# A change to a kernel

A Trainium2 kernel in raw Bass for eight cores. Each change is traced through the code before it is run; then its result is given, and at the end why.

## The inputs

From the reference program:

~~~python
kernel_name = 'mk_seq_preln_d1_jaxref_1024_db268a'
def setup_inputs(seed: int = 0):
    np.random.seed(seed)
    _w = jnp.asarray
    def _L0_attn_setup():
        import jax, jax.numpy as jnp
        import numpy as np
        NUM_HEADS = 1
        LN_EPS = 1e-05
        key = jax.random.key(seed)
        ks = jax.random.split(key, 4)
        B, L, D = (8, 4096, 1024)
        x = jax.random.normal(ks[0], (B, L, D), dtype=jnp.float32)
        qkv_w = jax.random.normal(ks[1], (3 * D, D), dtype=jnp.float32) * np.float32(np.sqrt(1.0 / D))
        qkv_b = jnp.zeros((3 * D,), dtype=jnp.float32)
        proj_w = jax.random.normal(ks[2], (D, D), dtype=jnp.float32) * np.float32(np.sqrt(1.0 / D))
        proj_b = jnp.zeros((D,), dtype=jnp.float32)
        return {'x': x, 'norm_w': jnp.ones((D,), dtype=jnp.float32), 'norm_b': jnp.zeros((D,), dtype=jnp.float32), 'qkv_w': qkv_w, 'qkv_b': qkv_b, 'proj_w': proj_w, 'proj_b': proj_b}
    _L0_attn_in = _L0_attn_setup()
    def _L0_ffn_setup():
        import jax, jax.numpy as jnp
        import numpy as np
        MANT_BITS = 8
        _PWL_X = jnp.linspace(-4.0, 4.0, 33, dtype=jnp.float32)
        _PWL_Y = 0.5 * _PWL_X * (1.0 + jax.lax.erf(_PWL_X / jnp.sqrt(jnp.float32(2.0))))
        def float2fix(x, mantissa_bits):
            s = jnp.float32(2.0 ** mantissa_bits)
            q = jnp.round(x * s) / s
            return x + jax.lax.stop_gradient(q - x)
        def pwlin_gelu_basic(x, mantissa_bits_in, mantissa_bits_out):
            xq = float2fix(x, mantissa_bits_in)
            y = jnp.interp(xq, _PWL_X, _PWL_Y)
            y = jnp.where(xq > 4.0, xq, jnp.where(xq < -4.0, jnp.float32(0.0), y))
            return float2fix(y, mantissa_bits_out)
        key = jax.random.key(seed)
        k_x, k_w1, k_b1, k_w2, k_b2 = jax.random.split(key, 5)
        dim, ff_dim = (1024, 4096)
        B, S = (32, 512)
        sc1 = 1.0 / np.sqrt(dim)
        sc2 = 1.0 / np.sqrt(ff_dim)
        return {'x': jax.random.normal(k_x, (B, S, dim), dtype=jnp.float32), 'w1': jax.random.uniform(k_w1, (dim, ff_dim), jnp.float32, -sc1, sc1), 'b1': jax.random.uniform(k_b1, (ff_dim,), jnp.float32, -sc1, sc1), 'w2': jax.random.uniform(k_w2, (ff_dim, dim), jnp.float32, -sc2, sc2), 'b2': jax.random.uniform(k_b2, (dim,), jnp.float32, -sc2, sc2)}
    _L0_ffn_in = _L0_ffn_setup()
    _d = {
        "L0_attn_x": _L0_attn_in["x"],
        "L0_attn_norm_w": _L0_attn_in["norm_w"],
        "L0_attn_norm_b": _L0_attn_in["norm_b"],
        "L0_attn_qkv_w": _L0_attn_in["qkv_w"],
        "L0_attn_qkv_b": _L0_attn_in["qkv_b"],
        "L0_attn_proj_w": _L0_attn_in["proj_w"],
        "L0_attn_proj_b": _L0_attn_in["proj_b"],
        "L0_ffn_w1": _L0_ffn_in["w1"],
        "L0_ffn_b1": _L0_ffn_in["b1"],
        "L0_ffn_w2": _L0_ffn_in["w2"],
        "L0_ffn_b2": _L0_ffn_in["b2"],
    }
    _x0 = _d["L0_attn_x"]
    _d["L0_attn_x"] = jax.random.normal(jax.random.fold_in(jax.random.key(seed), 1), (16, 2048, 1024), dtype=_x0.dtype)
    del _x0
    return _d
~~~

## The kernel

This version passes the check below. Parts that the changes do not touch are left out, as marked.

~~~python
import contextlib
import numpy as np
import ml_dtypes
import concourse.bass as bass
import concourse.mybir as mybir
from concourse.bass_utils import run_bass_kernel_spmd
F32 = mybir.dt.float32
BF16 = mybir.dt.bfloat16
I32 = mybir.dt.int32
AF = mybir.ActivationFunctionType
ALU = mybir.AluOpType
AX = mybir.AxisListType
T = 4096
TB = 2048
NB = 16
D = 1024
FF = 4096
NF = 32
LAG = 5
LAG0 = 8
N_TOKENS = [[24], [25, 26], [27], [28, 29], [30], [31], [], [], []]
NX = 4
NE = 5
RB_SLOT = [8, 4]
WQ_SLOTS = [10, 11, 12, 13]
HALF_SLOTS = [g for g in range(2, 16) if g not in WQ_SLOTS]
N_HALVES = len(HALF_SLOTS)
SCALE = float(np.float32(1.0) / np.float32(np.sqrt(np.float32(2048.0))))
EPS = 1e-5
BASE = 1152
CAP = 229344
OFF_Z = BASE
OFF_WQ = OFF_Z + 32768
OFF_WK = OFF_WQ + 16384
OFF_P = OFF_WK + 16384
OFF_GW = OFF_P + 16384
OFF_WV = OFF_GW + 16384
OFF_TM = OFF_WV + 16384
OFF_ZT = OFF_TM + 16384
OFF_N = OFF_ZT + 32768
OFF_EZ = OFF_N + 16384
OFF_RING = OFF_EZ + 4096
OFF_RB = OFF_RING + 6 * 4096
OFF_NW = OFF_RB + 4096
OFF_ROWS = OFF_NW + 4096
OFF_BVR = OFF_ROWS + 4096
OFF_SMALL = OFF_BVR + 2048
DTB = {F32: 4, BF16: 2, I32: 4}
LO = [0, 1, 2, 3]
HI = [4, 5, 6, 7]
XB = [LO, HI]
YB = [HI, LO]
G_GROUPS = [(0, 512, 1024, 0, 0), (1, 640, 1024, 1, 0), (7, 896, 1024, 1, 384), (2, 768, 1024, 2, 0),
            (6, 768, 1024, 2, 256), (3, 896, 1024, 3, 0), (5, 640, 1024, 3, 128), (3, 384, 896, 4, 0),
            (2, 256, 768, 5, 0), (4, 512, 1024, 6, 0), (1, 128, 640, 7, 0), (0, 0, 512, 8, 0)]
G_BANK = [[0, 1, 2, 3, 6, 5, 7, 4, 0], [2, 3, 1, 2, 3, 0, 1, 2, 3]]
G_ORDER = [0, 1, 2, 3, 4, 5, 6, 9, 7, 8, 10, 11]
G_SLOTS = [[0], [1, 2], [3, 4], [5, 6], [7], [8], [9], [10], [11]]
OUT0_SLOTS = {0: [0, 1], 1: [2], 2: [3], 3: [4], 4: [5], 6: [6], 7: [7], 8: [8]}
TR_PLACE = {7: (1, 0), 6: (2, 0), 5: (3, 0), 4: (0, 0), 3: (0, 512), 2: (3, 640), 1: (2, 768)}
RING_UNITS = ([("T", 0, k) for k in range(8)] + [("X", 1, t) for t in range(16)]
# ... lines 62 to 65 left out
UNIT = {unit: u for u, unit in enumerate(RING_UNITS)}
def score_pair(b, qt):
    return (XB[b] if qt % 4 < 2 else YB[b])[2 * (qt % 2)]
def n_bank(b, s):
    return [4, 5, 6, 7, 2, 3][s % 6] if b == 1 else s % 8
def n_slot(b, i):
    if b == 1:
        return i if i < 4 else i + 1
    return i if i < 8 else i + 2
def n_tile_of(b, s):
    return s if s < RB_SLOT[b] else s - 2 + b
def h_bank(n):
    if n < NE:
        return n % 2
    return 4 + (n % 4 if n < 32 else 2 * (n % 2))
def build_program():
    nc = bass.Bass("TRN2", target_bir_lowering=False, dynamic_dma_scratch_size=1024)
    def din(name, shape, dtype=F32):
        return nc.dram_tensor(name, shape, dtype, kind="ExternalInput").ap()
# ... lines 85 to 101 left out
    ys = nc.dram_tensor("ys", [T, D], F32, kind="ExternalOutput").ap()
    mscr = nc.dram_tensor("mscr", [2, TB], F32, kind="Internal").ap()
    rbscr = nc.dram_tensor("rbscr", [2, D], F32, kind="Internal").ap()
    z2scr = nc.dram_tensor("z2scr", [T, D], BF16, kind="Internal").ap()
    x1scr = nc.dram_tensor("x1scr", [T, D], F32, kind="Internal").ap()
    with contextlib.ExitStack() as stack:
        E = stack.enter_context
        def sb(name, shape, dtype, off):
            need = DTB[dtype]
            for s_ in shape[1:]:
                need *= s_
            assert off + need <= CAP, (name, off, need)
            return nc.alloc_sbuf_tensor_at(name, list(shape), dtype, offset=off)
        Z = sb("Z", [128, 16, 1024], BF16, OFF_Z)
# ... lines 116 to 122 left out
        mm_ = sb("mm_", [128, 8, 1024], BF16, OFF_TM)
        xo = [sb(f"xo{i}", [128, 1024], F32, OFF_TM + 4096 * i) for i in range(4)]
        zt = sb("zt", [128, 8, 2048], BF16, OFF_ZT)
        nn = sb("nn", [128, 8, 1024], BF16, OFF_N)
# ... lines 127 to 134 left out
        xin = [sb(f"xin{i}", [128, 1024], F32, xin_off[i]) for i in range(16)]
        rbb = sb("rbb", [128, 1024], F32, OFF_RB)
        b2b = sb("b2b", [128, 1024], F32, OFF_RB)
        nwb = sb("nwb", [128, 1024], F32, OFF_NW)
# ... lines 139 to 161 left out
        def kb_of(n):
            return kbe[n % 2] if n < NE else kb[(n - NE) % 3]
        def ga_of(n):
            return gae[n % 2] if n < NE else ga[(n - NE) % 3]
        def gb_of(n):
            return gbe[n % 2] if n < NE else gb[(n - NE) % 3]
        def rbits_of(n):
            return rbe[n % 2] if n < NE else rbits[(n - NE) % 5]
        small_next = [OFF_SMALL]
        def small(name, shape, dtype=F32):
            need = DTB[dtype]
            for s_ in shape[1:]:
                need *= s_
            off = small_next[0]
            small_next[0] = off + (need + 31) // 32 * 32
            return sb(name, shape, dtype, off)
# ... lines 178 to 186 left out
        mv = small("mv", [128, 32, 2])
        sd = small("sd", [128, 32])
        sr = small("sr", [128, 32])
        nms = small("nms", [128, 32])
        sdx = small("sdx", [128, 32])
        sx = small("sx", [128, 32])
        A1 = small("A1", [128, 32])
        A2 = small("A2", [128, 32])
        mv2 = small("mv2", [128, 32, 2])
        sd2 = small("sd2", [128, 32])
        sr2 = small("sr2", [128, 32])
        nms2 = small("nms2", [128, 32])
        mx = small("mx", [128, 16])
        mxb = small("mxb", [128, 16])
        su = small("su", [128, 16])
        rc = small("rc", [128, 16])
        sc = small("sc", [128, 8])
        colq = small("colq", [128, 8, 2], BF16)
        colk = small("colk", [128, 8, 2], BF16)
        bvn = small("bvn", [128, 8])
        bvs = small("bvs", [128, 8])
        ceps = small("ceps", [128, 1])
        ceps2 = small("ceps2", [128, 1])
        c025 = small("c025", [128, 1])
        ones = small("ones", [128, 1])
        warm = small("warm", [128, 1])
        pf = E(nc.psum_tensor("pf", [128, 4096], F32))
        def bank(i, n=512, off=0):
            return pf[:, 512 * i + off:512 * i + off + n]
        def bank16(i):
            return pf[:, 512 * i:512 * (i + 1)].bitcast(BF16)
        names = ["d_const", "d_nwb", "d_nbb", "d_rows", "d_pb", "d_rbst", "d_rbb", "d_b2", "d_ms", "d_half", "d_ye", "d_half1",
                 "pe_g", "pe_mt", "pe_tr", "pe_t1", "pe_sum", "pe_mv", "pe_s", "pe_m", "pe_n", "pe_rb", "pe_out",
                 "pe_h", "pe_y", "pe_o", "pe_z",
                 "v_set", "v_z", "v_mt", "v_bn", "v_st", "v_sr", "v_nms", "v_ap", "v_a12", "v_g", "v_t1", "v_sc", "v_col", "v_rows",
                 "v_max", "v_mb", "v_bv", "v_bvs", "v_bvr", "v_rc", "v_m", "v_n", "v_rb",
                 "v_acc", "v_x1", "v_bn2", "v_st2", "v_sr2", "v_bits", "v_ar", "v_d", "v_mul", "v_h", "v_u", "v_o",
                 "a_sd", "a_z", "a_sdx", "a_tr", "a_t1", "a_exp", "a_w", "a_m", "a_n", "a_tl", "a_sd2",
                 "a_z2", "a_k", "a_g", "a_i",
                 "g_acc", "g_ms", "g_nms", "g_nms2", "g_zt", "g_rb", "g_d", "g_b2"]
        S = {n: E(nc.semaphore(n)) for n in names}
        d_ring = [E(nc.semaphore(f"d_ring{i}")) for i in range(6)]
        d_x1st = [E(nc.semaphore(f"d_x1st{i}")) for i in range(4)]
        d_z2st = [E(nc.semaphore(f"d_z2st{i}")) for i in range(2)]
        d_z2cm = [E(nc.semaphore(f"d_z2cm{i}")) for i in range(2)]
        d_xh = [E(nc.semaphore(f"d_xh{i}")) for i in range(NX)]
        d_out = [E(nc.semaphore(f"d_out{i}")) for i in range(NX)]
        d_xin = [E(nc.semaphore(f"d_xin{i}")) for i in range(16)]
        d_mrow = [E(nc.semaphore(f"d_mrow{i}")) for i in range(4)]
        d_wq = [E(nc.semaphore(f"d_wq{i}")) for i in range(4)]
        d_wk = [E(nc.semaphore(f"d_wk{i}")) for i in range(2)]
        d_wv = [E(nc.semaphore(f"d_wv{i}")) for i in range(2)]
        d_p = [E(nc.semaphore(f"d_p{i}")) for i in range(2)]
        d_w1 = [E(nc.semaphore(f"d_w1{i}")) for i in range(8)]
        d_w2b = d_w1
        d_w2a = [E(nc.semaphore(f"d_w2a{i}")) for i in range(8)]
        def landed(eng, u):
            eng.wait_ge(d_ring[u % 6], 16 * (u // 6 + 1))
        def sync_program(s):
            def wait_slot(u):
                kind, b, i = RING_UNITS[u - 6]
                if kind == "T":
                    s.wait_ge(S["g_zt"], 16 * b + i + 1)
                elif kind == "X":
                    s.wait_ge(S["a_z"], 16 + i + 1)
                else:
                    s.wait_ge(S["a_tl"], 16 * b + i + 1)
            def load(u):
                if u >= 6:
                    wait_slot(u)
                kind, b, i = RING_UNITS[u]
                if kind == "T":
                    src = xt_h[b][128 * (i % 8):128 * (i % 8 + 1), 1024 * (i // 8):1024 * (i // 8 + 1)]
                else:
                    src = x_tile(16 * b + i)
                s.dma_start(out=ring[u % 6][:], in_=src).then_inc(d_ring[u % 6], 16)
            def store_means(b):
                s.wait_ge(S["v_mt"], b + 1)
                s.dma_start(out=mscr[b].rearrange("(t p) -> t p", p=128), in_=mt[:]).then_inc(S["d_ms"], 16)
            def load_mean_row(b, h):
                s.wait_ge(S["d_ms"], 16 * (b + 1))
                s.dma_start(out=mrow[2 * b + h][:],
                            in_=mscr[b, 1024 * h:1024 * (h + 1)].partition_broadcast(128)
                            ).then_inc(d_mrow[2 * b + h], 16)
            def load_bias_rows():
                s.dma_start(out=bqk[0:2, :], in_=bq2_h).then_inc(S["d_rows"], 16)
                s.dma_start(out=bqk[32:34, :], in_=bk2_h).then_inc(S["d_rows"], 16)
            def load_z2cm(c, js=range(8)):
                for j in js:
                    s.dma_start(out=z2cm[c % 2][:, j, :],
                                in_=z2scr[512 * c:512 * (c + 1), 128 * j:128 * (j + 1)],
                                transpose=True).then_inc(d_z2cm[c % 2], 16)
            def x_tile(g):
                return xs[128 * g:128 * (g + 1), :]
# ... lines 281 to 292 left out
            store_means(0)
            s.dma_start(out=rbb[:, 256:512], in_=pbg_h).then_inc(S["d_pb"], 16)
            load_mean_row(0, 0)
            for u in range(UNIT["X", 1, 6]):
                load(u)
            s.wait_ge(S["pe_s"], 8)
            load_mean_row(0, 1)
            for u in range(UNIT["X", 1, 6], UNIT["T", 0, 8] + 6):
                load(u)
            def store_z2(g):
                s.wait_ge(S["a_z2"], g + 1)
                s.dma_start(out=z2scr[128 * g:128 * (g + 1), :], in_=z2b[g % 2][:]).then_inc(d_z2st[g % 2], 16)
            def out_stores(b):
                u = UNIT["T", 0, 8] + 6 if b == 0 else UNIT["O", 1, 6]
                for m in range(16):
                    g = 16 * b + m
                    last = min(UNIT["O", b, min(m + 1, 15)] + 6, UNIT["O", b, 15])
                    while u <= last:
                        load(u)
                        u += 1
                    if b == 0 and m == 8:
                        store_means(1)
                    if b == 1 and m == 11:
                        s.wait_ge(S["pe_out"], 24)
                        s.wait_ge(S["a_i"], NE)
                        s.dma_start(out=yt[:, 0:NE, 0, :, :].rearrange("p r t k -> p r (t k)"), in_=ye[:]
                                    ).then_inc(S["d_ye"], 16)
                    s.wait_ge(S["v_x1"], g + 1)
                    s.dma_start(out=x1scr[128 * g:128 * (g + 1), :], in_=xo[g % 4][:]).then_inc(d_x1st[g % 4], 16)
                    if m >= 1:
                        store_z2(g - 1)
                store_z2(16 * b + 15)
            out_stores(0)
            s.wait_ge(S["pe_out"], 16)
            load_bias_rows()
            s.wait_ge(S["v_g"], 24)
            load_mean_row(1, 0)
            for u in range(UNIT["T", 1, 0], UNIT["T", 1, 6]):
                load(u)
            load_mean_row(1, 1)
            s.wait_ge(S["g_rb"], 16)
            s.wait_ge(S["v_x1"], 16)
            s.dma_start(out=rbb[:, 256:512], in_=pbg_h).then_inc(S["d_pb"], 16)
            for u in range(UNIT["T", 1, 6], UNIT["O", 1, 0]):
                load(u)
            s.wait_ge(S["g_zt"], 24)
            s.wait_ge(d_z2st[0], 128)
            s.wait_ge(d_z2st[1], 128)
            load_z2cm(0, range(4))
            s.wait_ge(S["pe_s"], 16)
            load_z2cm(0, range(4, 8))
            for u in range(UNIT["O", 1, 0], UNIT["O", 1, 6]):
                load(u)
            out_stores(1)
            s.wait_ge(S["g_rb"], 32)
            s.dma_start(out=b2b[:], in_=b2b_h).then_inc(S["d_b2"], 16)
            s.wait_ge(S["a_tl"], 32)
            for i in range(4):
                s.wait_ge(d_x1st[i], 128)
            for i in range(2):
                s.wait_ge(d_z2st[i], 256)
            def half_tile(ap, c, k):
                r = 128 * (4 * c + k % 4)
                return ap[r:r + 128, 512 * (k // 4):512 * (k // 4 + 1)]
            def load_half(n):
                if n >= NX:
                    s.wait_ge(d_out[n % NX], 16 * (n // NX))
                s.dma_start(out=xh[n % NX][:], in_=half_tile(x1scr, n // 8, n % 8)).then_inc(d_xh[n % NX], 16)
            load_z2cm(1)
            for n in range(NX - 1):
                load_half(n)
            for n in range(64):
                c, k = n // 8, n % 8
                if k == 0 and c < 6:
                    s.wait_ge(S["pe_h"], 32 * (c + 1))
                    load_z2cm(c + 2)
                if n + NX - 1 < 64:
                    load_half(n + NX - 1)
                if n < 63:
                    s.wait_ge(S["v_o"], n + 1)
                    s.dma_start(out=half_tile(ys, c, k), in_=xh[n % NX][:]).then_inc(d_out[n % NX], 16)
            for p in range(2):
                s.wait_ge(S["v_o"], 64 + p)
                s.dma_start(out=half_tile(ys, 7, 7)[:, 256 * p:256 * (p + 1)],
                            in_=xh[63 % NX][:, 256 * p:256 * (p + 1)]).then_inc(d_out[63 % NX], 16)
            for i in range(NX):
                s.wait_ge(d_out[i], 16 * len(range(i, 64, NX)) + (16 if i == 63 % NX else 0))
        def tensor_program(t):
            def g_mm(b, idx, tile, start, stop):
                row, c0, c1, gb_, off = G_GROUPS[idx]
                first = off == 0
                return t.matmul(bank(G_BANK[b][gb_], c1 - c0, off), Z[:, tile, 128 * row:128 * (row + 1)],
                                Z[:, tile, c0:c1], start=start, stop=stop, skip_group_check=not first)
            def transposes(b, j):
                if j == 7 or b == 1:
                    t.wait_ge(S["d_const"], 48)
                bk, off = TR_PLACE[j]
                out = bank16(bk)
                for i in range(j):
                    mm = t.transpose(out[:, off + 128 * i:off + 128 * (i + 1)], gm[:, i, 128 * j:128 * (j + 1)],
                                     ident[:])
                mm.then_inc(S["pe_tr"], 1)
            def col_sums(b, bk):
                if b == 0:
                    t.wait_ge(S["v_acc"], 3)
                else:
                    t.wait_ge(S["g_acc"], N_HALVES + 22)
                for j in range(8):
                    mm = t.matmul(bank(bk, 1, j), acc[:, 128 * j:128 * (j + 1)], ones[:], start=True, stop=True)
                mm.then_inc(S["pe_sum"], 1)
            def mean_rows(b):
                t.wait_ge(S["g_ms"], 5 * (b + 1))
                for i in range(3):
                    mm = t.matmul(pf[0:16, 256:384], mpart[:, i, :], ident[:], start=(i == 0), stop=(i == 2),
                                  skip_group_check=True)
                mm.then_inc(S["pe_mt"], 1)
# ... lines 409 to 447 left out
            def score_biases(b, qt):
                pair = score_pair(b, qt)
                first = qt % 4 >= 2
                if qt in (6, 7):
                    t.wait_ge(S["a_exp"], 8 * b + qt - 3)
                for h in range(2):
                    mm = t.matmul(bank(pair + h), rq[32 * h:32 * h + 2, 128 * qt:128 * (qt + 1)],
                                  rk[32 * h:32 * h + 2, 512 * h:512 * (h + 1)], start=first, stop=not first)
                if not first:
                    mm.then_inc(S["pe_s"], 1)
# ... lines 458 to 471 left out
            def wait_m(b, i):
                t.wait_ge(S["v_m"] if i % 2 else S["a_m"], 8 * b + i // 2 + 1)
# ... lines 474 to 493 left out
            def wait_n_slot(b, s):
                if s == RB_SLOT[b]:
                    t.wait_ge(S["v_rb"], b + 1)
                else:
                    j = n_tile_of(b, s)
                    t.wait_ge(S["v_n"] if j % 2 else S["a_n"], 8 * b + j // 2 + 1)
            def w1_col(ft, j):
                o = 512 * (j % 2) + 128 * (ft % 4)
                return slice(o, o + 128)
            def ffn1(c, ft):
                n = 32 * c + ft
                if n >= 33:
                    t.wait_ge(S["a_k"], n - 1 if n >= 34 else 31)
                elif n >= NE + 4:
                    t.wait_ge(S["a_k"], n - 3)
                elif 2 <= n < NE:
                    t.wait_ge(S["a_k"], n - 1)
                if c == 0 and ft % 4 == 0:
                    t.wait_ge(d_w1[ft // 4], 32)
# ... lines 513 to 545 left out
            def n_stage_0():
                n_first(0)
                for s in range(4, 18):
                    if s == 9:
                        continue
                    if s >= 8:
                        wait_n_slot(0, 1 if s == 17 else s - 8)
                    n_tile(0, s)
            def n_stage_1():
                n_first(1)
                t.wait_ge(d_z2cm[0], 128)
                ffn1(0, 0)
                for s in range(4, 17):
                    if s >= 6:
                        wait_n_slot(1, s - 6)
                    n_tile(1, s)
                    if s % 2 == 1 and s < 13:
                        ffn1(0, (s - 3) // 2)
            def out_tile(b, m):
# ... lines 565 to 568 left out
                if m % 8 == 0:
                    t.wait_ge(S["g_zt"], g + 8)
                for d in range(8):
                    if b == 1 and m == 0 and d == 0:
                        t.wait_ge(S["a_k"], NE)
                    if m == 0:
                        t.wait_ge(S["a_n"], 8 * b + max(d + 1, 6))
# ... lines 576 to 663 left out
            def y_tile(c, ft, tt):
                q, r = ft // 8, ft % 8
                return yt[:, r, q, tt, :] if c % 2 == 0 else yt[:, r, tt, q, :]
            def first_half(c, ft):
                t.wait_ge(S["a_i"], 32 * c + ft + 1)
                if c == 0 and ft == 0:
                    t.wait_ge(S["d_ye"], 16)
# ... lines 671 to 680 left out
            def last_quarter(r, p):
                if r == 0 and p == 0:
                    t.wait_ge(S["v_u"], 62)
                for q in range(4):
                    mm = t.matmul(bank([7, 4][p], 256), y_tile(7, 8 * q + r, 3),
                                  w2[1][:, 4 * r + q, 256 * p:256 * (p + 1)],
                                  start=(r == 0 and q == 0), stop=(r == 7 and q == 3))
                if r == 7:
                    mm.then_inc(S["pe_z"], 1)
            def second_half(c, tt, r):
                if r == 0:
# ... lines 692 to 695 left out
                    else:
                        t.wait_ge(S["a_k"], 30 + 2 * tt)
                if c == 0 and tt == 0:
                    t.wait_ge(d_w2b[r], 48)
                if tt == 0:
                    t.wait_ge(S["a_i"], 32 * c + 24 + r + 1)
                for q in range(4):
                    mm = t.matmul(bank(HALF1_BANKS[tt % 2]), y_tile(c, 8 * q + r, tt), w2[1][:, 4 * r + q, :],
# ... lines 704 to 742 left out
        def vector_program(v):
# ... lines 744 to 764 left out
            def finish_stats(g):
                v.wait_ge(S["a_sd"], g + 1)
                v.reciprocal(out=sr[:, g:g + 1], in_=sd[:, g:g + 1]).then_inc(S["v_sr"], 1)
                if 1 <= g < 16:
                    return
                v.wait_ge(S["v_sr"], g + 1)
                v.tensor_scalar(out=nms[:, g:g + 1], in0=mv[:, g, 0:1], scalar1=sr[:, g:g + 1], scalar2=-1.0,
                                op0=ALU.mult, op1=ALU.mult).then_inc(S["v_nms"], 1)
            def accumulate_last(k):
                if k == 12:
                    v.wait_ge(S["g_acc"], N_HALVES + 7)
                    v.wait_ge(S["a_z"], 16)
                else:
                    v.wait_ge(S["v_acc"], k - 12)
                v.tensor_tensor(out=acc[:], in0=acc[:], in1=Z[:, k + 1, :], op=ALU.add).then_inc(S["v_acc"], 1)
            def mean_evict(b):
                v.wait_ge(S["pe_mt"], b + 1)
                if b == 1:
                    v.wait_ge(S["d_ms"], 16)
                v.tensor_copy(out=mt[:], in_=pf[0:16, 256:384]).then_inc(S["v_mt"], 1)
            def residual_scales(b):
                o = slice(16 * b, 16 * (b + 1))
                v.wait_ge(S["a_sdx"], b + 1)
                v.reciprocal(out=sx[:, o], in_=sdx[:, o]).then_inc(S["v_ap"], 1)
                v.wait_ge(S["v_ap"], b + 1)
                v.tensor_scalar(out=A1[:, o], in0=sx[:, o], scalar1=1.0, scalar2=None, op0=ALU.add)
                v.scalar_tensor_tensor(out=A2[:, o], in0=mv[:, o, 0], scalar=-1.0, in1=sx[:, o],
                                       op0=ALU.mult, op1=ALU.mult).then_inc(S["v_a12"], 1)
            def gram_evict(b, idx):
                row, c0, c1, gb_, off = G_GROUPS[idx]
                v.scalar_tensor_tensor(out=gm[:, row, c0:c1], in0=bank(G_BANK[b][gb_], c1 - c0, off),
                                       scalar=nwc[:, row:row + 1], in1=nwb[:, c0:c1],
                                       op0=ALU.mult, op1=ALU.mult).then_inc(S["v_g"], 1)
            def t1_evict(b, i):
                h, d = i // 8, 7 - i % 8 if b == 0 else i % 8
                if b == 1 and h == 0:
                    v.wait_ge(d_x1st[d // 2], 64)
                    v.wait_ge(S["a_z2"], 12 + d // 2 + 1)
                v.wait_ge(S["pe_t1"], 16 * b + i + 1)
                v.tensor_copy(out=t1m[:, d, 512 * h:512 * (h + 1)],
                              in_=bank(YB[b][3 - i % 4])).then_inc(S["v_t1"], 1)
            def columns(b, bk):
# ... lines 807 to 816 left out
                v.scalar_tensor_tensor(out=colq[:, :, 0], in0=nbc, scalar=2048.0, in1=sc[:],
                                       op0=ALU.mult, op1=ALU.add).then_inc(S["v_col"], 1)
            def query_row(b, h, p):
                o = 512 * YB[b][3]
                v.scalar_tensor_tensor(out=rq[p:p + 2, 512 * h:512 * (h + 1)], in0=bqk[0:2, 512 * h:512 * (h + 1)],
                                       scalar=c2[:], in1=pf[32 * h:32 * h + 2, o:o + 512], op0=ALU.mult,
                                       op1=ALU.add).then_inc(S["v_rows"], 1)
            def key_row(b, h):
                o, p = 512 * YB[b][3], 64 + 32 * h
                v.tensor_tensor(out=rk[32 * h:32 * h + 2, 512 * h:512 * (h + 1)], in0=pf[p:p + 2, o:o + 512],
                                in1=bqk[32:34, 512 * h:512 * (h + 1)], op=ALU.add).then_inc(S["v_rows"], 1)
            def bias_rows(b):
                v.wait_ge(S["d_rows"], 32 * (b + 1))
                if b == 1:
                    v.wait_ge(S["pe_s"], 8)
                    v.wait_ge(S["g_zt"], 16)
                v.wait_ge(S["pe_mv"], b + 1)
                query_row(b, 0, 0)
# ... lines 835 to 839 left out
            def row_maximum(b, qt):
                n = 8 * b + qt
                pair = score_pair(b, qt)
                v.wait_ge(S["pe_s"], n + 1)
                v.reduce_max(out=mx[:, n:n + 1], in_=pf[:, 512 * pair:512 * pair + 1024],
                             axis=AX.X).then_inc(S["v_max"], 1)
                v.wait_ge(S["v_max"], n + 1)
                v.tensor_scalar(out=mxb[:, n:n + 1], in0=mx[:, n:n + 1], scalar1=-SCALE, scalar2=None,
                                op0=ALU.mult).then_inc(S["v_mb"], 1)
            def row_scale(b, qt):
                n = 8 * b + qt
                v.wait_ge(S["a_exp"], n + 1)
                v.reciprocal(out=rc[:, n:n + 1], in_=su[:, n:n + 1]).then_inc(S["v_rc"], 1)
            def softmax(b, between):
                row_maximum(b, 0)
                for qt in range(1, 8):
                    between(qt - 1)
                    row_maximum(b, qt)
                    row_scale(b, qt - 1)
                row_scale(b, 7)
            def bias_v(j):
                v.wait_ge(d_wv[j // 4], 32)
                if j == 0:
                    v.wait_ge(S["d_nbb"], 16)
                else:
                    v.wait_ge(S["v_bv"], j)
                v.scalar_tensor_tensor(out=junk[:], in0=wv[:, j, :], scalar=1.0, in1=nbb[:], op0=ALU.mult,
                                       op1=ALU.mult, accum_out=bvn[:, j:j + 1]).then_inc(S["v_bv"], 1)
            def bias_v_rows():
                v.wait_ge(S["v_bv"], 8)
                v.tensor_tensor(out=bvs[:], in0=bvn[:], in1=bvc, op=ALU.add).then_inc(S["v_bvs"], 1)
                v.wait_ge(S["v_bvs"], 1)
                for j in range(8):
                    v.tensor_scalar(out=bvr[:, j, :], in0=ident[:, 0:32], scalar1=0.0, scalar2=bvs[:, j:j + 1],
                                    op0=ALU.mult, op1=ALU.add).then_inc(S["v_bvr"], 1)
            def m_evict(b, i):
                v.wait_ge(S["pe_m"], 16 * b + i + 1)
                v.tensor_copy(out=mm_[:, i // 2, 512 * (i % 2):512 * (i % 2 + 1)],
                              in_=bank((XB[b] + YB[b])[i % 8])).then_inc(S["v_m"], 1)
            def n_evict(b, i):
                v.wait_ge(S["pe_n"], 16 * b + i + 1)
                if i == 1:
                    v.wait_ge(S["g_zt"], 8 if b == 0 else 32)
                v.tensor_scalar(out=nn[:, i // 2, 512 * (i % 2):512 * (i % 2 + 1)],
                                in0=bank(n_bank(b, n_slot(b, i))), scalar1=nwc[:, i // 2:i // 2 + 1],
                                scalar2=None, op0=ALU.mult).then_inc(S["v_n"], 1)
            def rb_evict(b):
                v.wait_ge(S["d_pb"], 16 * (b + 1))
                v.wait_ge(S["pe_rb"], b + 1)
                o = 512 * n_bank(b, RB_SLOT[b])
                v.tensor_tensor(out=rbb[:, 0:256], in0=pf[:, o:o + 256], in1=rbb[:, 256:512],
                                op=ALU.add).then_inc(S["v_rb"], 1)
            def x1_tile(b, m):
                g = 16 * b + m
                pair = YB[b][2 * (m % 2)]
                v.wait_ge(S["pe_out"], g + 1)
                v.wait_ge(S["g_rb"], g + 1)
                v.scalar_tensor_tensor(out=xo[g % 4][:], in0=pf[:, 512 * pair:512 * pair + 1024],
                                       scalar=sr[:, g:g + 1], in1=xo[g % 4][:], op0=ALU.mult,
                                       op1=ALU.add).then_inc(S["v_x1"], 1)
            def x1_scale(g):
                v.wait_ge(S["a_sd2"], g + 1)
                v.reciprocal(out=sr2[:, g:g + 1], in_=sd2[:, g:g + 1]).then_inc(S["v_sr2"], 1)
            def x1_stats(g):
                v.wait_ge(S["v_x1"], g + 1)
                if g >= 2:
                    v.wait_ge(S["v_st2"], g - 1)
                else:
                    v.wait_ge(S["v_st"], 32)
                for h in range(2):
                    v.bn_stats(out=bn[g % 2][:, h, :], in_=xo[g % 4][:, 512 * h:512 * (h + 1)]
                               ).then_inc(S["v_bn2"], 1)
                v.wait_ge(S["v_bn2"], 2 * g + 2)
                v.bn_aggr(out=mv2[:, g, :], in_=bn[g % 2][:]).then_inc(S["v_st2"], 1)
            def out_stage(b):
                for m in range(16):
                    if b == 0:
                        for k in OUT0_SLOTS.get(m, []):
                            v.wait_ge(S["pe_g"], 12 + G_SLOTS[k][-1] + 1)
                            for idx in G_SLOTS[k]:
                                gram_evict(1, idx)
                        if m == 0:
                            columns(1, 0)
                            mean_evict(1)
                    x1_tile(b, m)
                    if m >= 1:
                        x1_scale(16 * b + m - 1)
                    x1_stats(16 * b + m)
                x1_scale(16 * b + 15)
            stats(0)
            finish_stats(0)
            v.wait_ge(S["v_nms"], 1)
            v.tensor_scalar(out=Z[:, 0, 512:1024], in0=xin[0][:, 512:1024], scalar1=sr[:, 0:1], scalar2=nms[:, 0:1],
                            op0=ALU.mult, op1=ALU.add).then_inc(S["v_z"], 1)
            stats(1)
            finish_stats(1)
# ... lines 936 to 993 left out
            def low_bits(n):
                v.wait_ge(S["a_k"], n + 1)
                if n < NE:
                    if n >= 2:
                        v.wait_ge(S["a_i"], n - 1)
                elif n >= NE + 5:
                    v.wait_ge(S["a_i"], n - 4)
                elif n >= NE + 3:
                    v.wait_ge(d_z2st[n - NE - 3], 256)
                elif n == NE + 2:
                    v.wait_ge(S["a_tl"], 32)
                v.tensor_scalar(out=rbits_of(n)[:], in0=kb_of(n)[:], scalar1=63, scalar2=None,
                                op0=ALU.bitwise_and).then_inc(S["v_bits"], 1)
            def high_bits(n):
                v.wait_ge(S["v_bits"], n + 1)
                v.tensor_scalar(out=kb_of(n)[:], in0=kb_of(n)[:], scalar1=-64, scalar2=None,
                                op0=ALU.bitwise_and).then_inc(S["v_ar"], 1)
            def difference(n):
                v.wait_ge(S["a_g"], n + 1)
                v.tensor_tensor(out=gb_of(n)[:], in0=gb_of(n)[:], in1=ga_of(n)[:],
                                op=ALU.subtract).then_inc(S["v_d"], 1)
            def weigh(n):
                if n < 32:
                    v.wait_ge(S["v_d"], n + 1)
                else:
                    v.wait_ge(S["g_d"], n - 31)
                v.scalar_tensor_tensor(out=gb_of(n)[:], in0=rbits_of(n)[:], scalar=4.0, in1=gb_of(n)[:],
                                       op0=ALU.mult, op1=ALU.mult).then_inc(S["v_mul"], 1)
            def interpolate(n):
                v.wait_ge(S["v_mul"], n + 1)
                v.scalar_tensor_tensor(out=rbits_of(n)[:], in0=ga_of(n)[:], scalar=256.0, in1=gb_of(n)[:],
                                       op0=ALU.mult, op1=ALU.add).then_inc(S["v_h"], 1)
            def early_bits(n):
                low_bits(n)
                high_bits(n)
            def early_values(n):
                difference(n)
                weigh(n)
                interpolate(n)
# ... lines 1033 to 1044 left out
            def out_quarter(p):
                cs = slice(256 * p, 256 * (p + 1))
                v.wait_ge(S["pe_z"], p + 1)
                v.wait_ge(S["v_o"], 63 + p)
                v.tensor_tensor(out=ub[:, cs], in0=bank([7, 4][p], 256),
                                in1=b2b[:, 512 + 256 * p:768 + 256 * p], op=ALU.add).then_inc(S["v_u"], 1)
                v.wait_ge(S["v_u"], 64 + p)
                v.wait_ge(d_xh[63 % NX], 16 * (63 // NX + 1))
                v.scalar_tensor_tensor(out=xh[63 % NX][:, cs], in0=ub[:, cs], scalar=float(2.0 ** -8),
                                       in1=xh[63 % NX][:, cs], op0=ALU.mult, op1=ALU.add).then_inc(S["v_o"], 1)
            def out_half(n):
                c, h, tt = n // 8, (n % 8) // 4, n % 4
# ... lines 1057 to 1062 left out
                if n == 0:
                    v.wait_ge(S["g_b2"], 1)
                    v.wait_ge(S["a_tl"], 32)
                if n >= 1:
                    v.wait_ge(S["v_o"], n)
                v.tensor_tensor(out=ub[:], in0=bank([5, 7][tt % 2] if h else tt),
                                in1=b2b[:, 512 * h:512 * (h + 1)], op=ALU.add).then_inc(S["v_u"], 1)
                v.wait_ge(S["v_u"], n + 1)
                v.wait_ge(d_xh[n % NX], 16 * (n // NX + 1))
                v.scalar_tensor_tensor(out=xh[n % NX][:], in0=ub[:], scalar=float(2.0 ** -8),
                                       in1=xh[n % NX][:], op0=ALU.mult, op1=ALU.add).then_inc(S["v_o"], 1)
            out_steps = {4: 0, 5: 1, 7: 2, 8: 3, 10: 4, 16: 5, 24: 6}
            for n in range(NE, 259):
# ... lines 1076 to 1097 left out
        def scalar_program(a):
            a.wait_ge(S["v_set"], 1)
            a.activation(out=warm[:], in_=ceps[:], func=AF.Sqrt)
            def std(g):
                a.wait_ge(S["v_st"], g + 1)
                a.activation(out=sd[:, g:g + 1], in_=mv[:, g, 1:2], func=AF.Sqrt, bias=ceps2[:],
                             scale=float(1.0 + EPS)).then_inc(S["a_sd"], 1)
            def normalise(g):
                if 1 <= g < 16:
                    a.wait_ge(S["g_nms"], g)
                else:
                    a.wait_ge(S["v_nms"], 1 if g == 0 else g - 14)
# ... lines 1110 to 1124 left out
            def std_residual(b):
                o = slice(16 * b, 16 * (b + 1))
                a.wait_ge(S["v_st"], 16 * (b + 1))
                a.activation(out=sdx[:, o], in_=mv[:, o, 1], func=AF.Sqrt, bias=ceps[:],
                             scale=1.0).then_inc(S["a_sdx"], 1)
            def mirror(b, j):
                bk, off = TR_PLACE[j]
                a.wait_ge(S["pe_tr"], 7 * b + 8 - j)
                a.activation(out=gm[:, j, 0:128 * j], in_=bank16(bk)[:, off:off + 128 * j], func=AF.Copy,
                             scale=1.0).then_inc(S["a_tr"], 1)
            def t1_evict(b, i):
                h, d = i // 8, 7 - i % 8 if b == 0 else i % 8
                if b == 1 and h == 0:
                    a.wait_ge(d_x1st[d // 2], 64)
                    a.wait_ge(S["a_z2"], 12 + d // 2 + 1)
                a.wait_ge(S["pe_t1"], 16 * b + i + 1)
                a.activation(out=t1m[:, d, 512 * h:512 * (h + 1)], in_=bank(YB[b][3 - i % 4]), func=AF.Copy,
                             scale=1.0).then_inc(S["a_t1"], 1)
            def weights(b, qt):
                n = 8 * b + qt
                a.wait_ge(S["v_rc"], n + 1)
                a.activation(out=wsm[:, qt, :], in_=eb[n % 2][:], func=AF.Copy,
                             scale=rc[:, n:n + 1]).then_inc(S["a_w"], 1)
# ... lines 1148 to 1165 left out
            def m_evict(b, i):
                a.wait_ge(S["pe_m"], 16 * b + i + 1)
                a.activation(out=mm_[:, i // 2, 512 * (i % 2):512 * (i % 2 + 1)],
                             in_=bank((XB[b] + YB[b])[i % 8]), func=AF.Copy, scale=1.0).then_inc(S["a_m"], 1)
            def n_evict(b, i):
                a.wait_ge(S["pe_n"], 16 * b + i + 1)
                if i == 0:
                    a.wait_ge(S["v_bv"], 8)
                    a.wait_ge(S["g_zt"], 8 if b == 0 else 32)
                    a.wait_ge(S["v_rows"], 6 * (b + 1))
                a.activation(out=nn[:, i // 2, 512 * (i % 2):512 * (i % 2 + 1)],
                             in_=bank(n_bank(b, n_slot(b, i))), func=AF.Copy,
                             scale=nwc[:, i // 2:i // 2 + 1]).then_inc(S["a_n"], 1)
            def store_row(b):
                a.wait_ge(S["v_rb"], b + 1)
                for q in range(4):
                    a.dma_start(out=rbscr[b:b + 1, 256 * q:256 * (q + 1)],
                                in_=rbb[32 * q:32 * q + 1, 0:256]).then_inc(S["d_rbst"], 16)
            def spread_row(b):
                a.wait_ge(S["d_rbst"], 64 * (b + 1))
                a.dma_start(out=rbb[:], in_=rbscr[b].partition_broadcast(128)).then_inc(S["d_rbb"], 16)
            def residual(b, m):
                g = 16 * b + m
# ... lines 1189 to 1194 left out
                if m >= 4:
                    a.wait_ge(d_x1st[g % 4], 64 * b + 16 * (m // 4))
                    a.wait_ge(S["a_z2"], g - 3)
                a.activation(out=xo[g % 4][:], in_=ring[u % 6][:], func=AF.Identity, bias=A2[:, g:g + 1],
                             scale=A1[:, g:g + 1]).then_inc(S["a_tl"], 1)
            def std2(g):
                a.wait_ge(S["v_st2"], g + 1)
                a.activation(out=sd2[:, g:g + 1], in_=mv2[:, g, 1:2], func=AF.Sqrt, bias=ceps[:],
                             scale=1.0).then_inc(S["a_sd2"], 1)
            def normalise2(b, g):
                m = g - 16 * b
                a.wait_ge(S["g_nms2"], g + 1)
                if m == 0:
                    a.wait_ge(S["pe_sum"], 2)
                    a.wait_ge(S["a_w"], 8 * (b + 1))
                if m >= 2:
                    a.wait_ge(d_z2st[g % 2], 128 * b + 16 * (m // 2))
                a.activation(out=z2b[g % 2][:], in_=xo[g % 4][:], func=AF.Identity, bias=nms2[:, g:g + 1],
                             scale=sr2[:, g:g + 1]).then_inc(S["a_z2"], 1)
            def hidden(n):
                if n == 0:
                    a.wait_ge(S["v_set"], 2)
                a.wait_ge(S["pe_h"], n + 1)
                if n >= NE + 3 or 2 <= n < NE:
                    a.wait_ge(S["a_g"], n - (2 if n >= NE else 1))
                a.activation(out=kb_of(n)[:], in_=bank(h_bank(n)), func=AF.Identity,
                             bias=b1x[:, n % 32:n % 32 + 1], scale=256.0).then_inc(S["a_k"], 1)
            def gelus(n):
                a.wait_ge(S["v_ar"], n + 1)
                if n >= NE + 3 or 2 <= n < NE:
                    a.wait_ge(S["v_h"], n - (2 if n >= NE else 1))
                elif n == NE + 2:
                    a.wait_ge(S["a_tl"], 32)
                a.activation(out=ga_of(n)[:], in_=kb_of(n)[:], func=AF.Gelu, scale=float(2.0 ** -8))
                a.activation(out=gb_of(n)[:], in_=kb_of(n)[:], func=AF.Gelu, bias=c025[:],
                             scale=float(2.0 ** -8)).then_inc(S["a_g"], 1)
            def activations(n):
                c, q, r = n // 32, n % 32 // 8, n % 8
                a.wait_ge(S["v_h"], n + 1)
                if c >= 1:
                    a.wait_ge(S["pe_y"], n - 31)
                if n < NE:
                    a.activation(out=ye[:, n, :], in_=rbits_of(n)[:], func=AF.Copy, scale=1.0).then_inc(S["a_i"], 1)
                    return
                a.activation(out=yt[:, r, q, :, :] if c % 2 == 0 else yt[:, r, :, q, :],
                             in_=rbits_of(n)[:].rearrange("p (a b) -> p a b", a=4), func=AF.Copy,
                             scale=1.0).then_inc(S["a_i"], 1)
            def out_stage(b):
                residual(b, 0)
# ... lines 1244 to 1328 left out
        def gpsimd_program(g_):
            def token_shift(g):
                g_.wait_ge(S["v_sr"], g + 1)
                g_.tensor_scalar(out=nms[:, g:g + 1], in0=mv[:, g, 0:1], scalar1=sr[:, g:g + 1], scalar2=-1.0,
                                 op0=ALU.mult, op1=ALU.mult).then_inc(S["g_nms"], 1)
            def accumulate_half(k, h):
                cs = slice(512 * h, 512 * (h + 1))
                g_.wait_ge(S["a_z"], k + 2)
                if k == 0:
                    g_.wait_ge(S["v_z"], 1)
                else:
                    g_.wait_ge(S["g_acc"], 2 * k - 1 + h)
                g_.tensor_tensor(out=acc[:, cs], in0=Z[:, 0, cs] if k == 0 else acc[:, cs], in1=Z[:, k + 1, cs],
                                 op=ALU.add).then_inc(S["g_acc"], 1)
            def accumulate(b, ks):
                if b == 1:
                    g_.wait_ge(S["a_w"], 8)
                for k in ks:
                    t0 = k + 1
                    g_.wait_ge(S["a_z"], 16 * b + t0 + 1)
                    if b == 0 or k >= 1:
                        g_.wait_ge(S["g_acc"], N_HALVES + (7 + k if b else k - N_HALVES // 2))
                    g_.tensor_tensor(out=acc[:], in0=Z[:, 0, :] if k == 0 else acc[:], in1=Z[:, t0, :],
                                     op=ALU.add).then_inc(S["g_acc"], 1)
            def split_means(b):
                m = mv[:, 16 * b:16 * (b + 1), 0]
                g_.wait_ge(S["v_st"], 16 * (b + 1))
                if b == 1:
                    g_.wait_ge(S["pe_mt"], 1)
                g_.tensor_copy(out=mpart[:, 0, :], in_=m).then_inc(S["g_ms"], 1)
                g_.wait_ge(S["g_ms"], 5 * b + 1)
                g_.tensor_tensor(out=mrest[0][:], in0=m, in1=mpart[:, 0, :], op=ALU.subtract).then_inc(S["g_ms"], 1)
                g_.wait_ge(S["g_ms"], 5 * b + 2)
                g_.tensor_copy(out=mpart[:, 1, :], in_=mrest[0][:]).then_inc(S["g_ms"], 1)
                g_.wait_ge(S["g_ms"], 5 * b + 3)
                g_.tensor_tensor(out=mrest[1][:], in0=mrest[0][:], in1=mpart[:, 1, :],
                                 op=ALU.subtract).then_inc(S["g_ms"], 1)
                g_.wait_ge(S["g_ms"], 5 * b + 4)
                g_.tensor_copy(out=mpart[:, 2, :], in_=mrest[1][:]).then_inc(S["g_ms"], 1)
            def centre(b, k):
                u = UNIT["T", b, k]
                h, j = k // 8, k % 8
                if j == 0:
                    g_.wait_ge(d_mrow[2 * b + h], 16)
                    if b == 1:
                        g_.wait_ge(S["pe_out"], 8 * (h + 1))
                landed(g_, u)
                g_.tensor_tensor(out=zt[:, j, 1024 * h:1024 * (h + 1)], in0=ring[u % 6][:], in1=mrow[2 * b + h][:],
                                 op=ALU.subtract).then_inc(S["g_zt"], 1)
            def pair(w, i):
                return w[:, 2 * i:2 * i + 2, :].rearrange("p a b -> p (a b)")
            def load_wq(i):
                h, j = i // 2, 4 * (i % 2)
                g_.dma_start(out=wq[:, h, j:j + 4, :].rearrange("p a b -> p (a b)"),
                             in_=wq_h[i]).then_inc(d_wq[i], 16)
            def load_wk(i):
                g_.dma_start(out=pair(wk, i), in_=wk_h[i]).then_inc(d_wk[i // 2], 16)
            def load_wv(i):
                g_.dma_start(out=pair(wv, i), in_=wv_h[i]).then_inc(d_wv[i // 2], 16)
            def load_p(i):
                g_.dma_start(out=pair(pw, i), in_=p_h[i]).then_inc(d_p[i // 2], 16)
            def load_w1(i):
                g_.dma_start(out=pair(w1, i), in_=w1_h[i]).then_inc(d_w1[i // 2], 16)
            def load_w2a(k):
                g_.dma_start(out=w2[0][:, 4 * k:4 * k + 4, :].rearrange("p a b -> p (a b)"),
                             in_=w2_h[0, k]).then_inc(d_w2a[k], 16)
            def load_w2b(r):
                g_.wait_ge(d_w1[r], 32)
                g_.dma_start(out=w2[1][:, 4 * r:4 * r + 4, :].rearrange("p a b -> p (a b)"),
                             in_=w2_h[1, r]).then_inc(d_w2b[r], 16)
            def add_row(b, m):
                g = 16 * b + m
                g_.wait_ge(S["a_tl"], g + 1)
                g_.tensor_tensor(out=xo[g % 4][:], in0=xo[g % 4][:], in1=rbb[:], op=ALU.add).then_inc(S["g_rb"], 1)
            def scale_tile(g):
                g_.wait_ge(S["v_sr2"], g + 1)
                g_.tensor_scalar(out=nms2[:, g:g + 1], in0=mv2[:, g, 0:1], scalar1=sr2[:, g:g + 1],
                                 scalar2=-1.0, op0=ALU.mult, op1=ALU.mult).then_inc(S["g_nms2"], 1)
            for g in range(1, 16):
                token_shift(g)
                if g in WQ_SLOTS:
                    load_wq(WQ_SLOTS.index(g))
                elif g in HALF_SLOTS:
                    k = HALF_SLOTS.index(g)
                    accumulate_half(k // 2, k % 2)
            split_means(0)
            for k in range(5, 9):
                accumulate(0, [k])
                load_wk(k - 5)
            for k in range(9, 12):
                accumulate(0, [k])
                load_wv(k - 9)
            load_wv(3)
            for i in range(4):
                load_p(i)
            for k in range(8):
                centre(0, k)
            accumulate(1, range(15))
            split_means(1)
            centre(0, 8)
            g_.wait_ge(S["d_rbb"], 16)
            add_row(0, 0)
            add_row(0, 1)
            centre(0, 9)
            add_row(0, 2)
            for m in range(1, 17):
                scale_tile(m - 1)
                if m + 2 < 16:
                    add_row(0, m + 2)
                if m < 7:
                    centre(0, 9 + m)
            g_.wait_ge(S["pe_g"], 24)
            for k in range(16):
                if k % 2 == 0:
                    load_w1(k // 2)
                centre(1, k)
            g_.wait_ge(d_z2cm[0], 128)
            g_.wait_ge(S["pe_mv"], 2)
            g_.wait_ge(S["pe_s"], 16)
            for i in range(8, 16):
                load_w1(i)
            g_.wait_ge(S["pe_m"], 32)
            for k in range(2):
                load_w2a(k)
            g_.wait_ge(S["d_rbb"], 32)
            add_row(1, 0)
            add_row(1, 1)
            add_row(1, 2)
            for m in range(1, 17):
                scale_tile(15 + m)
                if m + 2 < 16:
                    add_row(1, m + 2)
            for i in range(2):
                g_.wait_ge(d_z2st[i], 256)
            for i in range(4):
                g_.wait_ge(d_x1st[i], 128)
            g_.wait_ge(S["d_ye"], 16)
            for k in range(2, 4):
                load_w2a(k)
            g_.wait_ge(d_z2cm[1], 128)
            for k in range(4, 8):
                load_w2a(k)
            for k in range(8):
                load_w2b(k)
            g_.wait_ge(S["d_b2"], 16)
            g_.tensor_scalar(out=b2b[:], in0=b2b[:], scalar1=256.0, scalar2=None,
                             op0=ALU.mult).then_inc(S["g_b2"], 1)
            for n in range(32, 256):
                g_.wait_ge(S["a_g"], n + 1)
                g_.tensor_tensor(out=gb_of(n)[:], in0=gb_of(n)[:], in1=ga_of(n)[:],
                                 op=ALU.subtract).then_inc(S["g_d"], 1)
        blk = E(nc.Block())
        blk.sync(sync_program)
        blk.tensor(tensor_program)
        blk.vector(vector_program)
        blk.scalar(scalar_program)
        blk.gpsimd(gpsimd_program)
    return nc
_CACHE = {}
def kernel(L0_attn_x, L0_attn_norm_w, L0_attn_norm_b, L0_attn_qkv_w, L0_attn_qkv_b,
           L0_attn_proj_w, L0_attn_proj_b, L0_ffn_w1, L0_ffn_b1, L0_ffn_w2, L0_ffn_b2):
    def f32(a):
        return np.ascontiguousarray(np.asarray(a, dtype=np.float32))
    x = f32(L0_attn_x)
# ... lines 1493 to 1496 left out
    def bcast(row):
        return np.ascontiguousarray(np.broadcast_to(row[None, :], (128, D)))
    def col(vec):
        return vec.reshape(-1, 128).T
    def pairs(slices):
        return f32(slices.reshape(-1, 2, 128, D).transpose(0, 2, 1, 3)).reshape(-1, 128, 2 * D)
# ... lines 1503 to 1530 left out
~~~

## The check

Each version is built for the chip and then run in the instruction-level simulator with its race detector on. The run must end, and the outputs must be finite and agree with the reference within bounds. A version can fail by a data race, a semaphore race, a deadlock, NaN or inf, wrong values, a read of memory that it has not written, or a refusal by the build. The simulator fills memory that was never written with NaN and refuses most reads of bytes that still belong to an earlier tile.

## Change 1, to the kernel above

~~~diff
--- before.py
+++ after.py
@@ -223,7 +223,7 @@
                  "v_acc", "v_x1", "v_bn2", "v_st2", "v_sr2", "v_bits", "v_ar", "v_d", "v_mul", "v_h", "v_u", "v_o",
                  "a_sd", "a_z", "a_sdx", "a_tr", "a_t1", "a_exp", "a_w", "a_m", "a_n", "a_tl", "a_sd2",
                  "a_z2", "a_k", "a_g", "a_i",
-                 "g_acc", "g_ms", "g_nms", "g_nms2", "g_zt", "g_rb", "g_d", "g_b2"]
+                 "g_acc", "g_ms", "g_nms", "g_nms2", "g_zt", "rb_add", "g_d", "g_b2"]
         S = {n: E(nc.semaphore(n)) for n in names}
         d_ring = [E(nc.semaphore(f"d_ring{i}")) for i in range(6)]
         d_x1st = [E(nc.semaphore(f"d_x1st{i}")) for i in range(4)]
@@ -330,7 +330,7 @@
             for u in range(UNIT["T", 1, 0], UNIT["T", 1, 6]):
                 load(u)
             load_mean_row(1, 1)
-            s.wait_ge(S["g_rb"], 16)
+            s.wait_ge(S["rb_add"], 16)
             s.wait_ge(S["v_x1"], 16)
             s.dma_start(out=rbb[:, 256:512], in_=pbg_h).then_inc(S["d_pb"], 16)
             for u in range(UNIT["T", 1, 6], UNIT["O", 1, 0]):
@@ -344,7 +344,7 @@
             for u in range(UNIT["O", 1, 0], UNIT["O", 1, 6]):
                 load(u)
             out_stores(1)
-            s.wait_ge(S["g_rb"], 32)
+            s.wait_ge(S["rb_add"], 32)
             s.dma_start(out=b2b[:], in_=b2b_h).then_inc(S["d_b2"], 16)
             s.wait_ge(S["a_tl"], 32)
             for i in range(4):
@@ -892,8 +892,12 @@
             def x1_tile(b, m):
                 g = 16 * b + m
                 pair = YB[b][2 * (m % 2)]
+                if g == 16:
+                    v.wait_ge(S["d_rbb"], 32)
+                    v.wait_ge(S["a_tl"], 17)
+                    v.tensor_tensor(out=xo[0][:], in0=xo[0][:], in1=rbb[:], op=ALU.add).then_inc(S["rb_add"], 1)
                 v.wait_ge(S["pe_out"], g + 1)
-                v.wait_ge(S["g_rb"], g + 1)
+                v.wait_ge(S["rb_add"], g + 1)
                 v.scalar_tensor_tensor(out=xo[g % 4][:], in0=pf[:, 512 * pair:512 * pair + 1024],
                                        scalar=sr[:, g:g + 1], in1=xo[g % 4][:], op0=ALU.mult,
                                        op1=ALU.add).then_inc(S["v_x1"], 1)
@@ -1399,7 +1403,7 @@
             def add_row(b, m):
                 g = 16 * b + m
                 g_.wait_ge(S["a_tl"], g + 1)
-                g_.tensor_tensor(out=xo[g % 4][:], in0=xo[g % 4][:], in1=rbb[:], op=ALU.add).then_inc(S["g_rb"], 1)
+                g_.tensor_tensor(out=xo[g % 4][:], in0=xo[g % 4][:], in1=rbb[:], op=ALU.add).then_inc(S["rb_add"], 1)
             def scale_tile(g):
                 g_.wait_ge(S["v_sr2"], g + 1)
                 g_.tensor_scalar(out=nms2[:, g:g + 1], in0=mv2[:, g, 0:1], scalar1=sr2[:, g:g + 1],
@@ -1451,7 +1455,6 @@
             for k in range(2):
                 load_w2a(k)
             g_.wait_ge(S["d_rbb"], 32)
-            add_row(1, 0)
             add_row(1, 1)
             add_row(1, 2)
             for m in range(1, 17):
~~~

### Trace

1. The diff, hunk by hunk.
 - Names list: `"g_rb"` becomes `"rb_add"`. The semaphore count is unchanged.
 - `sync_program`, before the second `pbg_h` load: the wait is now `S["rb_add"], 16`. It guards `rbb[:, 256:512]`.
 - `sync_program`, before the `b2b` load: the wait is now `S["rb_add"], 32`. It guards all of OFF_RB.
 - `x1_tile`: for g == 16, VectorE waits `d_rbb` 32 and `a_tl` 17, adds `rbb` into `xo[0]`, and increments `rb_add`. The later wait reads `rb_add` at g + 1.
 - `add_row`: GpSimd increments `rb_add`.
 - `gpsimd_program`: the call `add_row(1, 0)` is removed, and with it the wait on `a_tl` 17 there.

2. Does each renamed reference agree? Printed uses were the two sync waits, the `x1_tile` wait and the `add_row` increment, and all four change. Parts of `residual`, `out_stage` and others are left out; no printed line there names `g_rb`, and nothing is concluded from the unprinted ones.

3. Is the new instruction legal? `v.tensor_tensor(out=xo[0][:], in0=xo[0][:], in1=rbb[:], op=ALU.add)` takes two [128, 1024] F32 SBUF operands, each starting at partition 0, and writes SBUF in place. Both inputs start in the same quadrant, so the hang that the Trainium skill describes in "VectorE: DVE Perf Modes" for two inputs in different quadrants does not arise. No allocation is added. This closes.

4. Do the totals still match? For b = 0 GpSimd runs `add_row(0, 0)`, `(0, 1)`, `(0, 2)`, then `add_row(0, m + 2)` for m = 1 to 13, giving rows 3 to 15: 16 increments. For b = 1 it runs rows 1, 2 and then 3 to 15: 15 increments. VectorE adds one. The sum is 16 + 15 + 1 = 32, so the sync wait for 32 can be met, and only once everything has been incremented.

5. Can the sync wait for 16 be met by a wrong increment? VectorE's increment needs `d_rbb` at 32, that is `spread_row(1)`, which needs `d_rbst` at 128 and so `store_row(1)`, which waits `v_rb` 2. `rb_evict(1)` waits `d_pb` 32, and the second `d_pb` increment is the load issued after `s.wait_ge(S["rb_add"], 16)`. So VectorE's increment comes after this wait. GpSimd's row 17 follows `g_.wait_ge(S["d_rbb"], 32)`, which follows the same load. Only rows 0 to 15 can satisfy the wait. This closes.

6. Does the new wait create a cycle? VectorE now waits `d_rbb` 32 directly at g = 16. Formerly it waited `g_rb` 17, whose increment on GpSimd lay behind the same `d_rbb` 32 and `a_tl` 17. The dependency already existed through GpSimd, so VectorE gains no new predecessor. `spread_row(1)` needs `v_rb` 2 from VectorE's `rb_evict(1)`, which the earlier chain needed ahead of `x1_tile(1, 0)` as well. `residual(1, 0)`, which makes `a_tl` 17, has its m >= 4 waits skipped; its other lines are partly left out. No cycle is shown.

7. Are the operands of the new add ready? `a_tl` 17 is the increment carried by the activation that writes `xo[16 % 4]` = `xo[0]`. `d_rbb` 32 says both row broadcasts have landed in `rbb`. Both reads of the add are ordered after their writers.

8. Who can satisfy the wait after the add? At g = 16 the stream is:
 - `v.tensor_tensor(out=xo[0]...).then_inc(S["rb_add"], 1)`
 - `v.wait_ge(S["pe_out"], 17)`
 - `v.wait_ge(S["rb_add"], 17)`
 - `v.scalar_tensor_tensor(out=xo[0][:], ..., in1=xo[0][:])`
 The value is 16 before this, since rows 0 to 15 have all been counted. The intent is that VectorE's add makes it 17. Formerly the 17th increment was GpSimd's own row 16, issued ahead of row 17 on the same engine by the same loop.

9. Can GpSimd make it 17 first? After `d_rbb` 32 GpSimd runs `add_row(1, 1)`: g = 17, `g_.wait_ge(S["a_tl"], 18)`, an add on `xo[1]`, then an increment. Its printed waits are `d_rbb` 32 and `a_tl` 18 only. Neither depends on VectorE's add: `a_tl` 18 is the next residual, which writes `xo[1]`, and its printed m >= 4 waits do not apply to m = 1. `add_row(1, 2)` then waits `a_tl` 19 and increments again. So VectorE's increment and GpSimd's row 17 are concurrent, and either can be the one that raises `rb_add` from 16 to 17.

10. Does engine order on VectorE rescue the wait? If row 17 lands while VectorE's add is in flight, the wait for 17 passes without the add's completion, and `scalar_tensor_tensor` reads `xo[0]`. The Trainium skill says in "VectorE: DVE Perf Modes" that the DRAIN between VectorE instructions does not make a same-engine read-after-write safe without a semaphore. The `pe_out` 17 wait between them is for the matmuls; it does not name the add's completion. So the wait for 17 is the only guard on `xo[0]`, and a different engine's increment can meet it. This is a real fault, and the semaphore ambiguity comes ahead of the unordered read that it permits.

11. Later waits on the shared semaphore. At g = 17 the wait is for 18. `x1_stats(16)` has waited `v_x1` 17, whose producer follows the add. With both VectorE's add and row 17 counted, 18 means row 17 is done. For g = 18 the wait for 19 needs row 18 in the same way, because GpSimd issues its rows in order, each carrying its own increment. These depend on VectorE's add having been counted; on its own the ambiguity stays at 17.

12. The last trip: g = 31 waits 32, which needs all 32 increments. The sync wait for 32 before overwriting OFF_RB with `b2b` also covers VectorE's new read of `rbb`. No fault here.

13. Weighing. Counts, space, operands and the absence of a cycle in printed lines all hold. The fault is `v.wait_ge(S["rb_add"], 17)`: the increments of VectorE's own add and GpSimd's `add_row(1, 1)` reach it unordered. That pattern is present on every schedule, whatever the arrival order, while the stale read of `xo[0]` behind it needs a particular timing. The forecast is that the race detector reports a wait on `rb_add` that different increments can meet; a data race on `xo[0]` is the second possibility.

Verdict before the run: it fails with a semaphore race (chance of passing: 4 in 100).

### Result

The version failed with a semaphore race.

~~~text
SemaphoreRace: DVE (I-8963) waits for semaphore $182 rb_add >= 17, which can be met by DVE (I-8961) (incremented it to 17) and also by Pool (I-15365) (incremented it to 18): on hardware the wait may pass after either.
~~~

## Trying a fix

Step 9 found this: DVE I-8961, the add that makes `rb_add` 17, and Pool I-15365, `add_row(1, 1)`, are unordered before DVE I-8963's wait. Pool must count row 17 only after DVE's add; a wait there orders every later Pool row too.

~~~diff
--- before.py
+++ after.py
@@ -1456,4 +1456,5 @@
                 load_w2a(k)
             g_.wait_ge(S["d_rbb"], 32)
+            g_.wait_ge(S["rb_add"], 17)
             add_row(1, 1)
             add_row(1, 2)
~~~

Pool's new wait for 17 can be met only by VectorE's add, so row 17's increment follows the increment that the `x1_tile` wait counted. The total stays 32. The new risk is a cycle, but VectorE's add needs `d_rbb` 32 and `a_tl` 17, neither of which needs row 17 in the printed lines. The left-out lines leave a small doubt; `xo[0]` itself is ordered by `a_tl` and `rb_add`. Chance of passing: 94 in 100.

The patched version passed the check.

The run confirms that the wait for 17 before `add_row(1, 1)` clears the race and closes no cycle; the patched version was not run on a chip. It cures the fault and keeps the change. It gives up the overlap of rows 17 and later on GpSimd with VectorE's add. "Pool must count row 17 only after DVE's add" holds only while both share `rb_add`: a separate semaphore for VectorE's add would need no such order.

## Why change 1 failed

The message shows the rule that decides the case: where every increment is 1, as on `rb_add`, an increment that a wait did not count must not be able to meet it in place of one that it counted; it cannot if it is ordered after the wait, or after the increments that the wait counted. Row 17's increment was ordered after neither the wait for 17 nor VectorE's add. Before the change GpSimd made all 32 increments, row 16 before row 17, and that engine's order protected the wait at g = 16.

On a chip, an early Pool count would release `scalar_tensor_tensor` on `xo[0]` with only program order behind the add. The Trainium skill's VectorE page says that the DRAIN does not make a same-engine read-after-write safe, so stale values are possible. The wait on `pe_out` does not order the add. How often Pool's count arrives first is not run.

The trace in hindsight. Step 9 decided it. The counts of steps 4 and 8 recompute: 16 + 15 + 1 = 32, and 16 before the wait. Step 8 is false where it says "by the same loop": `add_row(1, 0)` and `add_row(1, 1)` were separate calls ahead of the loop, though on the same engine and in that order. Step 11 is right that 18 means row 17 is done: whether VectorE's add or row 18 supplies the other count, GpSimd increments in order, so row 17 is among them. Its remark that the ambiguity stays at 17 is not settled by the first run, because the message names only the wait for 17. In the patched version the question falls away, since rows 17 and 18 are both counted after VectorE's add. The first result settles which wait is reported first and that the wait for 16 and the build raised nothing earlier; the pass of the patched version shows no second fault behind it. The left-out parts of `residual` stay unread from step 6; the verdict does not rest on them.

To carry over. When one of a series of increments moves to another engine but keeps the shared semaphore, check at each wait on it whether an increment that the wait does not count can arrive in place of one that it does. Such an increment is safe when it is ordered after the wait, or after the increments that the wait counted; a correct total proves nothing about that.
